# Moving end-of-pipeline elementwise work from the Pool queue to the vector queue: softmax normalisation of the last two tiles and hidden-layer residual split of the last two groups

A Trainium2 kernel in raw Bass, reviewed for correctness before it was run.

## The reference

~~~python
import numpy as np
import jax
import jax.numpy as jnp
def _softmax(x, axis=-1):
    return jax.nn.softmax(x, axis=axis)
def _gelu(x):
    return jax.nn.gelu(x, approximate=True)
def _silu(x):
    return jax.nn.silu(x)
def _sigmoid(x):
    return jax.nn.sigmoid(x)
def _layernorm(x, axis=-1, eps=1e-05):
    m = jnp.mean(x, axis=axis, keepdims=True)
    v = jnp.var(x, axis=axis, keepdims=True)
    return (x - m) / jnp.sqrt(v + eps)
def _scatter_add(tgt, idx, src, axis=0):
    return tgt.at[idx].add(src)
def _segment_sum(src, seg, n):
    return jax.ops.segment_sum(src, seg, n)
kernel_name = 'mk_decoder_postln_d1_seqx_r4_73246c'
def setup_inputs(seed: int=0):
    np.random.seed(seed)
    _w = jnp.asarray
    def _rec_inputs():
        import jax
        import jax.numpy as jnp
        _rk = jax.random.key(seed)
        x = -0.0003929 + 0.9999 * jax.random.normal(jax.random.fold_in(_rk, 1), (4, 1024, 256), jnp.float32)
        _lenS = 1024 - jax.random.randint(jax.random.fold_in(_rk, 7), (4,), 0, max(1, 1024 // 4) + 1, jnp.int32)
        _lenS2 = 77 - jax.random.randint(jax.random.fold_in(_rk, 8), (4,), 0, max(1, 77 // 4) + 1, jnp.int32)
        _ctx_1024P = jax.random.normal(jax.random.fold_in(_rk, 11), (4, 16, 256), jnp.float32)
        _ctx_1024c = jax.random.dirichlet(jax.random.fold_in(_rk, 511), 0.3 * jnp.ones((16,), jnp.float32), (4, 77))
        _ctx_1024t = jnp.einsum('bsk,bkd->bsd', _ctx_1024c, _ctx_1024P)
        _ctx_1024t = _ctx_1024t * jax.lax.rsqrt(jnp.mean(jnp.square(_ctx_1024t)) + 1e-12) * 0.953939
        ctx_1024 = -0.000514642 + 1.00011 * (_ctx_1024t + 0.3 * jax.random.normal(jax.random.fold_in(_rk, 611), (4, 77, 256), jnp.float32))
        _validS = jnp.arange(1024)[None, :] < _lenS[:, None]
        _validS2 = jnp.arange(77)[None, :] < _lenS2[:, None]
        _causal = jnp.tril(jnp.ones((1024, 1024), dtype=bool))
        mask_BxS2_bk0 = jnp.logical_not(jnp.broadcast_to(_validS2[:, :], (4, 77)))
        return (x, ctx_1024, mask_BxS2_bk0)
    x, ctx_1024, mask_BxS2_bk0 = _rec_inputs()
    def _L0_attn_setup():
        import jax, jax.numpy as jnp
        import numpy as np
        H_HEADS = 16
        STATE_N = 64
        def _mamba2_forward(inp, W_logA, b_logA, W_XBC, b_XBC, W_gate, b_gate, W_out, b_out):
            B, T, D = inp.shape
            H, N = (H_HEADS, STATE_N)
            ch = D // H
            x = inp.reshape(B, T, H, ch)
            logA = jnp.einsum('hoc,bthc->btho', W_logA, x)[..., 0] + b_logA[:, 0]
            XBC = jax.nn.silu(jnp.einsum('hoc,bthc->btho', W_XBC, x) + b_XBC)
            X = XBC[..., :ch]
            Bm = XBC[..., ch:ch + N]
            Cm = XBC[..., ch + N:]
            cum = jnp.cumsum(jnp.swapaxes(logA, 1, 2), axis=-1)
            diff = cum[..., :, None] - cum[..., None, :]
            causal = jnp.tril(jnp.ones((T, T), dtype=bool))
            A_ss = jnp.where(causal, jnp.exp(jnp.where(causal, diff, 0.0)), 0.0)
            G = jnp.einsum('bihn,bjhn->bhij', Cm, Bm)
            Y = jnp.einsum('bhij,bjhc->bihc', A_ss * G, X)
            gate = jnp.einsum('hoc,bthc->btho', W_gate, x) + b_gate
            Yg = (gate * Y).reshape(B, T, D)
            return Yg @ W_out.T + b_out
        key = jax.random.key(seed)
        ks = jax.random.split(key, 9)
        B, T, D = (2, 256, 256)
        H, ch, N = (H_HEADS, D // H_HEADS, STATE_N)
        inp = jax.random.normal(ks[0], (B, T, D), dtype=jnp.float32)
        W_logA = jax.random.normal(ks[1], (H, 1, ch), dtype=jnp.float32) * 0.01
        b_logA = jnp.full((H, 1), -0.05, dtype=jnp.float32)
        W_XBC = jax.random.normal(ks[3], (H, ch + 2 * N, ch), dtype=jnp.float32) * (1.0 / np.sqrt(ch))
        b_XBC = jax.random.normal(ks[4], (H, ch + 2 * N), dtype=jnp.float32) * 0.02
        W_gate = jax.random.normal(ks[5], (H, ch, ch), dtype=jnp.float32) * (1.0 / np.sqrt(ch))
        b_gate = jax.random.normal(ks[6], (H, ch), dtype=jnp.float32) * 0.02
        W_out = jax.random.normal(ks[7], (D, D), dtype=jnp.float32) * (1.0 / np.sqrt(D))
        b_out = jax.random.normal(ks[8], (D,), dtype=jnp.float32) * 0.02
        return {'inp': inp, 'W_logA': W_logA, 'b_logA': b_logA, 'W_XBC': W_XBC, 'b_XBC': b_XBC, 'W_gate': W_gate, 'b_gate': b_gate, 'W_out': W_out, 'b_out': b_out}
    _L0_attn_all = _L0_attn_setup()
    _L0_attn_in = {k: v for k, v in _L0_attn_all.items() if k in ('W_logA', 'b_logA', 'W_XBC', 'b_XBC', 'W_gate', 'b_gate', 'W_out', 'b_out')}
    del _L0_attn_all
    def _L0_xattn_setup():
        import jax, jax.numpy as jnp
        import numpy as np
        DIM = 256
        HEADS = 16
        HEAD_DIM = DIM // HEADS
        B, N, S = (4, 1024, 128)
        key = jax.random.key(seed)
        ks = jax.random.split(key, 9)
        scale = DIM ** (-0.5)
        return {'x': jax.random.normal(ks[0], (B, N, DIM), dtype=jnp.float32), 'context': jax.random.normal(ks[1], (B, S, DIM), dtype=jnp.float32), 'context_mask': jax.random.uniform(ks[2], (B, S)) < 0.2, 'q_w': jax.random.normal(ks[3], (DIM, DIM), dtype=jnp.float32) * scale, 'q_b': jnp.zeros((DIM,), dtype=jnp.float32), 'kv_w': jax.random.normal(ks[4], (DIM, 2 * DIM), dtype=jnp.float32) * scale, 'kv_b': jnp.zeros((2 * DIM,), dtype=jnp.float32), 'proj_w': jax.random.normal(ks[5], (DIM, DIM), dtype=jnp.float32) * scale, 'proj_b': jnp.zeros((DIM,), dtype=jnp.float32)}
    _L0_xattn_all = _L0_xattn_setup()
    _L0_xattn_in = {k: v for k, v in _L0_xattn_all.items() if k in ('q_w', 'q_b', 'kv_w', 'kv_b', 'proj_w', 'proj_b')}
    del _L0_xattn_all
    def _L0_ffn_setup():
        import jax, jax.numpy as jnp
        import numpy as np
        HIDDEN = 256
        INTER = 1024
        key = jax.random.key(seed)
        k1, k2, k3, k4, k5 = jax.random.split(key, 5)
        hidden_states = jax.random.normal(k1, (4, 512, HIDDEN), dtype=jnp.float32)
        W1 = jax.random.normal(k2, (HIDDEN, INTER), dtype=jnp.float32) * (1.0 / np.sqrt(HIDDEN))
        b1 = jax.random.normal(k3, (INTER,), dtype=jnp.float32) * 0.02
        W2 = jax.random.normal(k4, (INTER, HIDDEN), dtype=jnp.float32) * (1.0 / np.sqrt(INTER))
        b2 = jax.random.normal(k5, (HIDDEN,), dtype=jnp.float32) * 0.02
        return {'hidden_states': hidden_states, 'W1': W1, 'b1': b1, 'W2': W2, 'b2': b2}
    _L0_ffn_all = _L0_ffn_setup()
    _L0_ffn_in = {k: v for k, v in _L0_ffn_all.items() if k in ('W1', 'b1', 'W2', 'b2')}
    del _L0_ffn_all
    return {'x': x, 'ctx_1024': ctx_1024, 'mask_BxS2_bk0': mask_BxS2_bk0, 'L0_attn_W_logA': _L0_attn_in['W_logA'], 'L0_attn_b_logA': _L0_attn_in['b_logA'], 'L0_attn_W_XBC': _L0_attn_in['W_XBC'], 'L0_attn_b_XBC': _L0_attn_in['b_XBC'], 'L0_attn_W_gate': _L0_attn_in['W_gate'], 'L0_attn_b_gate': _L0_attn_in['b_gate'], 'L0_attn_W_out': _L0_attn_in['W_out'], 'L0_attn_b_out': _L0_attn_in['b_out'], 'L0_xattn_q_w': _L0_xattn_in['q_w'], 'L0_xattn_q_b': _L0_xattn_in['q_b'], 'L0_xattn_kv_w': _L0_xattn_in['kv_w'], 'L0_xattn_kv_b': _L0_xattn_in['kv_b'], 'L0_xattn_proj_w': _L0_xattn_in['proj_w'], 'L0_xattn_proj_b': _L0_xattn_in['proj_b'], 'L0_ffn_W1': _L0_ffn_in['W1'], 'L0_ffn_b1': _L0_ffn_in['b1'], 'L0_ffn_W2': _L0_ffn_in['W2'], 'L0_ffn_b2': _L0_ffn_in['b2']}
def reference(x, ctx_1024, mask_BxS2_bk0, L0_attn_W_logA, L0_attn_b_logA, L0_attn_W_XBC, L0_attn_b_XBC, L0_attn_W_gate, L0_attn_b_gate, L0_attn_W_out, L0_attn_b_out, L0_xattn_q_w, L0_xattn_q_b, L0_xattn_kv_w, L0_xattn_kv_b, L0_xattn_proj_w, L0_xattn_proj_b, L0_ffn_W1, L0_ffn_b1, L0_ffn_W2, L0_ffn_b2):
    import jax
    import jax.numpy as jnp
    def _L0_attn_ref(inp, W_logA, b_logA, W_XBC, b_XBC, W_gate, b_gate, W_out, b_out):
        import jax, jax.numpy as jnp
        import numpy as np
        H_HEADS = 16
        STATE_N = 64
        def _mamba2_forward(inp, W_logA, b_logA, W_XBC, b_XBC, W_gate, b_gate, W_out, b_out):
            B, T, D = inp.shape
            H, N = (H_HEADS, STATE_N)
            ch = D // H
            x = inp.reshape(B, T, H, ch)
            logA = jnp.einsum('hoc,bthc->btho', W_logA, x)[..., 0] + b_logA[:, 0]
            XBC = jax.nn.silu(jnp.einsum('hoc,bthc->btho', W_XBC, x) + b_XBC)
            X = XBC[..., :ch]
            Bm = XBC[..., ch:ch + N]
            Cm = XBC[..., ch + N:]
            cum = jnp.cumsum(jnp.swapaxes(logA, 1, 2), axis=-1)
            diff = cum[..., :, None] - cum[..., None, :]
            causal = jnp.tril(jnp.ones((T, T), dtype=bool))
            A_ss = jnp.where(causal, jnp.exp(jnp.where(causal, diff, 0.0)), 0.0)
            G = jnp.einsum('bihn,bjhn->bhij', Cm, Bm)
            Y = jnp.einsum('bhij,bjhc->bihc', A_ss * G, X)
            gate = jnp.einsum('hoc,bthc->btho', W_gate, x) + b_gate
            Yg = (gate * Y).reshape(B, T, D)
            return Yg @ W_out.T + b_out
        return _mamba2_forward(inp, W_logA, b_logA, W_XBC, b_XBC, W_gate, b_gate, W_out, b_out)
    def _L0_xattn_ref(x, context, context_mask, q_w, q_b, kv_w, kv_b, proj_w, proj_b):
        import jax, jax.numpy as jnp
        import numpy as np
        DIM = 256
        HEADS = 16
        HEAD_DIM = DIM // HEADS
        B, N, S = (4, 1024, 128)
        b, n, c = x.shape
        s = context.shape[1]
        h, d = (HEADS, HEAD_DIM)
        scale = d ** (-0.5)
        q = (x @ q_w + q_b).reshape(b, n, h, d)
        kv = (context @ kv_w + kv_b).reshape(b, s, 2, h, d)
        k = kv[:, :, 0]
        v = kv[:, :, 1]
        attn = jnp.einsum('bnhd,bshd->bhns', q, k) * scale
        attn = jnp.where(context_mask[:, None, None, :], -jnp.inf, attn)
        attn = jax.nn.softmax(attn, axis=-1)
        out = jnp.einsum('bhns,bshd->bnhd', attn, v).reshape(b, n, c)
        return out @ proj_w + proj_b
    def _L0_ffn_ref(hidden_states, W1, b1, W2, b2):
        import jax, jax.numpy as jnp
        import numpy as np
        HIDDEN = 256
        INTER = 1024
        h = jax.nn.relu(jnp.einsum('bsh,hi->bsi', hidden_states, W1) + b1)
        return jnp.einsum('bsi,ih->bsh', h, W2) + b2
    x = _layernorm(x + _L0_attn_ref(x, L0_attn_W_logA, L0_attn_b_logA, L0_attn_W_XBC, L0_attn_b_XBC, L0_attn_W_gate, L0_attn_b_gate, L0_attn_W_out, L0_attn_b_out), axis=-1)
    x = _layernorm(x + _L0_xattn_ref(x, ctx_1024, mask_BxS2_bk0, L0_xattn_q_w, L0_xattn_q_b, L0_xattn_kv_w, L0_xattn_kv_b, L0_xattn_proj_w, L0_xattn_proj_b), axis=-1)
    x = _layernorm(x + _L0_ffn_ref(x, L0_ffn_W1, L0_ffn_b1, L0_ffn_W2, L0_ffn_b2), axis=-1)
    return x
_drawn_inputs = setup_inputs
def setup_inputs(seed=0):
    import zlib
    import numpy as np
    out = dict(_drawn_inputs(seed))
    spreads = {'L0_attn_b_logA': (-0.05000000074505806, 0.2),
     'L0_xattn_q_b': (0.0, 0.428),
     'L0_xattn_kv_b': (0.0, 0.1),
     'L0_xattn_proj_b': (0.0, 0.1)}
    factors = {'L0_attn_b_gate': 3.478, 'L0_attn_b_out': 58.526, 'L0_ffn_b1': 4.927, 'L0_ffn_b2': 3.525}
    for name, (base, spread) in spreads.items():
        noise = np.random.default_rng([zlib.crc32(name.encode()), seed]).standard_normal(out[name].shape)
        drawn = base * np.exp(spread * noise) if base else spread * noise
        out[name] = jnp.asarray(drawn.astype(out[name].dtype))
    for name, factor in factors.items():
        out[name] = (out[name] * factor).astype(out[name].dtype)
    return out
~~~

## The kernel before

This version passed the check below.

Parts that the change does not touch are left out, as marked.

~~~python
from contextlib import ExitStack
import numpy as np
import concourse.bass as bass
from concourse import mybir
F = mybir.dt.float32
R = mybir.dt.float32r
U8 = mybir.dt.uint8
ALU = mybir.AluOpType
ACT = mybir.ActivationFunctionType
AX = mybir.AxisListType.X
B, T, D, H, CH, NS, S = 4, 1024, 256, 16, 16, 64, 77
NT = B * T // 128
GT = 2
NG = NT // GT
TPB = T // 128
WT = 162
NEG = -1.0e30
EPS = 1e-5
SCALE = 0.25
HS = 8 * S
NBLK = 10
HP = 640
GW = 128 * GT
DMA = 16
KD = 10
SLOTS = range(-2, NT + 9)
# ... lines 27 to 34 left out
PV = list(pv_blocks())
# ... lines 36 to 41 left out
VP = list(v_blocks())
VC = -(-len(VP) // 4)
def is_tile(n):
    return 0 <= n < NT
def is_group(g):
    return 0 <= g < NG
def is_turned(n):
    return 0 <= n < NT - GT
def is_last(n):
    return NT - GT <= n < NT
def first(n):
# ... lines 53 to 80 left out
def build(nc, a, out):
    ctx = ExitStack()
    with ctx:
        def sb(name, shape, dt=F):
            return ctx.enter_context(nc.sbuf_tensor(name, shape, dt))
        def sem(name):
            return ctx.enter_context(nc.semaphore("s_" + name))
        d1 = nc.dram_tensor("turn_x1", (2, 4, 32, 4, 64), F, kind="Internal").ap()
        d2 = nc.dram_tensor("turn_x2", (2, 4, 32, 4, 64), F, kind="Internal").ap()
        d3 = nc.dram_tensor("turn_p", (2, 4, 32, 4, 320), F, kind="Internal").ap()
        psum = [ctx.enter_context(nc.psum_tensor(f"bank{i}", [128, 512], F)) for i in range(8)]
# ... lines 92 to 116 left out
        DL = sb("DL", [128, 2, 128], R)
        RB = sb("RB", [128, 2, 512], R)
        E = sb("E", [128, 4, 2, 4, 128])
# ... lines 120 to 122 left out
        ST = sb("ST", [128, 2, 128])
# ... lines 124 to 129 left out
        P = sb("P", [128, 2, HP])
        TP = sb("TP", [128, 4, NBLK, 32])
        PT = sb("PT", [128, 4, NBLK, 32])
# ... lines 133 to 140 left out
        mx = sb("mx", [128, 2, 16])
        rc = sb("rc", [128, 2, 16])
        st = sb("st", [128, 3, 2, 10])
        wbc = wbg[:, 0:4, :].rearrange("p (h k) m -> p h k m", h=2)
# ... lines 145 to 180 left out
        q_mm, q_T = sem("q_mm"), sem("q_T")
        s_mm, s_max, s_sub, p_exp, p_sum, p_rcp, p_norm = (
            sem("s_mm"), sem("s_max"), sem("s_sub"), sem("p_exp"), sem("p_sum"), sem("p_rcp"), sem("p_norm"))
        x2_put, p_put = (sem("x2_put0"), sem("x2_put1")), (sem("p_put0"), sem("p_put1"))
        p_zero, p_flip, pT, pv_mm, o_T, proj_mm = (
# ... lines 186 to 196 left out
        def _(eng):
# ... lines 198 to 218 left out
            def bc(g, kind):
                if not is_group(g):
                    return
                k = 2 * g + kind
# ... lines 223 to 250 left out
            def ecum(n):
                if not is_tile(n) or first(n):
                    return
                bk = b_ec[n] = banks.take(pe, ec_exp, not_first(n))
# ... lines 255 to 297 left out
            def inter(n):
                if not is_tile(n) or first(n):
                    return
                g = n // GT
# ... lines 302 to 309 left out
            def state_in(n):
                if not is_tile(n) or final(n):
                    return
                bk = b_state[n] = banks.take(pe, state, not_final(n))
# ... lines 314 to 321 left out
            def state_turn(n):
                if not is_tile(n) or final(n):
                    return
                bk = b_sT[n] = banks.take(pe, state_T, 2 * not_final(n))
# ... lines 326 to 339 left out
            def x1_turn(n):
                if not is_last(n):
                    return
                bk = b_turn["x1", n] = banks.take(pe, x1T, DMA * (n + 1))
# ... lines 344 to 348 left out
            def p_turn(n):
                if not is_last(n):
                    return
                for c in range(3):
                    b_turn["p", n, c] = banks.take(pe, pT, DMA * (n + 1))
                for m in range(NBLK):
                    pe.wait_ge(p_norm, 4 * n + 2 * (m // 5) + 2)
                    i = eng.transpose(b_turn["p", n, m // 4][:, 128 * (m % 4):128 * (m % 4) + 128],
                                      P[:, m // 5, 128 * (m % 5):128 * (m % 5) + 128], ident)
                    if m % 4 == 3 or m == NBLK - 1:
                        i.then_inc(p_turned, 1)
            def x2_turn(n):
                if not is_last(n):
                    return
                bk = b_turn["x2", n] = banks.take(pe, x2T, DMA * (n + 1))
# ... lines 364 to 377 left out
            def score(n):
# ... lines 379 to 383 left out
                for q in range(4):
                    eng.matmul(b_s[n, q][:, 0:4 * S], onesr[32 * q:32 * q + 1, :], mr[32 * q:32 * q + 1, n // TPB, :].unsqueeze(1).to_broadcast([1, 2, 2 * S]),
                               start=True, stop=False)
                pe.wait_ge(k_diag, 4)
# ... lines 388 to 414 left out
            def ffn1(g, ms):
                if not is_group(g):
                    return
                pe.wait_ge(w_lo, 2)
# ... lines 419 to 436 left out
            def warm(k):
                bk = banks.take(pe, warm_mm, k + 1)
                pe.wait_ge(ones, 1)
                for _ in range(8):
                    i = eng.matmul(bk[:, 0:512], onesr[:, :], onesr[:, :].unsqueeze(1).to_broadcast([128, 4, 128]),
                                   start=True, stop=True)
                i.then_inc(warm_mm, 1)
# ... lines 444 to 511 left out
        def _(eng):
# ... lines 513 to 533 left out
            def bc(g, kind):
                if not is_group(g):
                    return
                k, dst = 2 * g + kind, (Cc if kind else Bc)
# ... lines 538 to 553 left out
            def ecum(n):
                if not is_tile(n) or first(n):
                    return
                act.wait_ge(y_dec, not_first(n - 2))
# ... lines 558 to 571 left out
            def state_turn(n):
                if not is_tile(n) or final(n):
                    return
                act.wait_ge(s_zero, 1)
# ... lines 576 to 581 left out
            def x1_turn(n):
                if not is_last(n):
                    return
                act.wait_ge(q_mm, n)
# ... lines 586 to 588 left out
            def p_turn(n):
                if not is_last(n):
                    return
                act.wait_ge(pv_mm, n)
# ... lines 593 to 598 left out
            def x2_turn(n):
                if not is_last(n):
                    return
                act.wait_ge(u_lo, n)
# ... lines 603 to 632 left out
            def hidden(g, ms):
                if not is_group(g):
                    return
                act.wait_ge(w_lo, 4)
# ... lines 637 to 664 left out
        def _(eng):
            dve = Waits(eng)
            def start():
# ... lines 668 to 672 left out
                eng.scalar_tensor_tensor(out=tokb[:, :], in0=tokb[:, :].bitcast(F), scalar=negb, in1=tokraw,
                                         op0=ALU.mult, op1=ALU.add).then_inc(tokb_lo, 1)
                eng.memset(Xt[:, :, :, :], 0.0).then_inc(x_zero, 1)
            def start_rows():
# ... lines 677 to 680 left out
            def start_mask():
                eng.memset(P[:, 1, HS:HP], 0.0).then_inc(p_zero, 1)
                eng.memset(one_s, 1.0).then_inc(kv_one, 1)
                dve.wait_ge(ld_kv, 3 * DMA)
                eng.tensor_scalar(valid[:, :], mcol[:, :], -1.0, 1.0, ALU.mult, ALU.add).then_inc(kv_valid, 1)
                for b in range(B):
                    eng.tensor_scalar(mr[:, b, :].rearrange("p (h s) -> p h s", s=S),
                                      mrow[:, b * S:(b + 1) * S].unsqueeze(1).to_broadcast([128, 2, S]), NEG, None,
                                      ALU.mult).then_inc(mask_row, 1)
            def keys():
                bk = b_kv["n"]
                dve.wait_ge(n_valid, 1)
                eng.reciprocal(nval[:, :], bk[0:S, 0:B]).then_inc(v_norm, 1)
                dve.wait_ge(v_norm, 1)
                eng.tensor_tensor(nval[:, :], bk[0:S, 0:B], nval[:, :], ALU.mult).then_inc(v_norm, 1)
                dve.wait_ge(v_norm, 2)
                eng.tensor_tensor(valid[:, :], valid[:, :], nval[:, :], ALU.mult).then_inc(v_norm, 1)
                for m in range(2):
                    dve.wait_ge(k_mm, m + 1)
                    for r in range(2):
                        eng.tensor_scalar(kbd[:, :, m, r, :], b_kv["k", m][:, 0:B * S].rearrange("p (b s) -> p b s", s=S),
                                          kbc[:, m:m + 1], par[:, r:r + 1], ALU.add, ALU.mult).then_inc(k_diag, 1)
            def values():
                for b in range(B):
                    dve.wait_ge(v_mm, b + 1)
                    eng.tensor_tensor(vt[:, b, :, :], b_kv["v", b][0:S, 0:256].rearrange("p (h c) -> p h c", c=16),
                                      bv.rearrange("p (h c) -> p h c", c=16), ALU.add).then_inc(v_bias, 1)
                dve.wait_ge(v_norm, 3)
                for b in range(B):
                    dve.wait_ge(v_bias, b + 1)
                    eng.tensor_scalar(vt[:, b, :, :], vt[:, b, :, :], valid[:, b:b + 1], None,
                                      ALU.mult).then_inc(v_ready, 1)
            def log_a(n):
                if not is_tile(n):
                    return
                dve.wait_ge(ld_cmat, DMA)
                dve.wait_ge(cum_mm, n)
                for q in range(4):
                    v = b_tok[n, q][:, 0:2 * WT].rearrange("p (a c) -> p a c", c=WT)
                    to = la.rearrange("p (a r k) -> p a r k", a=2, r=2)[:, :, :, q:q + 5:4]
                    dve.wait_ge(tok_silu, 4 * n + q + 1)
                    eng.tensor_copy(to, v[:, :, 160:162].unsqueeze(3).to_broadcast([128, 2, 2, 2])).then_inc(la_cp, 1)
            def cum_rest(n):
                if not is_tile(n):
                    return
                dve.wait_ge(ld_cst, DMA)
                dve.wait_ge(cum_hi, n + 1)
                eng.scalar_tensor_tensor(out=DL[:, n % 2, :], in0=DL[:, n % 2, :].bitcast(F), scalar=negl,
                                         in1=b_cum[n][:, 0:128], op0=ALU.mult, op1=ALU.add).then_inc(cum_lo, 1)
            def a_times_g(n, u):
                if not is_tile(n):
                    return
                h = 2 * n + u
                for r in range(2):
                    dve.wait_ge(g_mm, 2 * h + r + 1)
                    dve.wait_ge(causal, 2 * h + r + 1)
                    eng.tensor_tensor(E[:, h % 4, r, :, :], b_g[n, u, r][:, :].rearrange("p (h t) -> p h t", h=4),
                                      E[:, h % 4, r, :, :], ALU.mult).then_inc(ag, 1)
            def y_decay(n):
                if not is_tile(n) or first(n):
                    return
                dve.wait_ge(wout_mm, n - 1)
                dve.wait_ge(ec_exp, not_first(n))
                dve.wait_ge(inter_mm, not_first(n))
                eng.tensor_tensor(yT[:, n % 2, :], b_inter[n][:, 0:256], ec[:, n % 2, :], ALU.mult).then_inc(y_dec, 1)
            def y_out(n):
                if not is_tile(n):
                    return
                yt = yT[:, n % 2, :]
                dve.wait_ge(y_mm, n + 1)
                if first(n):
                    dve.wait_ge(wout_mm, n - 1)
                    eng.tensor_copy(yt, b_y[n][:, 0:256]).then_inc(y_sum, 1)
                else:
                    dve.wait_ge(y_dec, not_first(n))
                    eng.tensor_tensor(yt, b_y[n][:, 0:256], yt, ALU.add).then_inc(y_sum, 1)
                dve.wait_ge(ld_cst, DMA)
                dve.wait_ge(gate_mm, n + 1)
                dve.wait_ge(y_sum, n + 1)
                for h in range(2):
                    c = slice(128 * h, 128 * h + 128)
                    i = eng.scalar_tensor_tensor(out=yT[:, n % 2, c], in0=b_gate[n][:, c], scalar=gbc[:, h:h + 1],
                                                 in1=yT[:, n % 2, c], op0=ALU.add, op1=ALU.mult)
                i.then_inc(y_gate, 1)
            def state_add(n):
                if not is_tile(n) or final(n):
                    return
                bk = b_state[n]
                dve.wait_ge(sT_mm, not_final(n - 1))
                dve.wait_ge(state_mm, not_final(n))
                if first(n):
                    eng.tensor_copy(ST[:, :, :], halves(bk[:, 0:256])).then_inc(state, 1)
                else:
                    dve.wait_ge(ec_exp, not_first(n))
                    for m in range(2):
                        i = eng.scalar_tensor_tensor(
                            out=ST[:, m, :], in0=ST[:, m, :], scalar=ec[:, n % 2, 128 * m + 127:128 * m + 128],
                            in1=bk[:, 128 * m:128 * m + 128], op0=ALU.mult, op1=ALU.add)
                    i.then_inc(state, 1)
            def norm_stats(k, n, bk, resid, r):
                s_ = st[:, k, n % 2, :]
                dve.wait_ge(ln_out[k], n - 1)
                eng.tensor_tensor(r, bk[:, 0:256], resid, ALU.add).then_inc(ln_add[k], 1)
                dve.wait_ge(ln_add[k], n + 1)
                eng.bn_stats(s_[:, 0:6], r).then_inc(ln_stats[k], 1)
                dve.wait_ge(ln_stats[k], n + 1)
                eng.bn_aggr(s_[:, 6:8], s_[:, 0:6]).then_inc(ln_aggr[k], 1)
            def norm_out(k, n, r):
                s_ = st[:, k, n % 2, :]
                dve.wait_ge(ln_rstd[k], n + 1)
                eng.tensor_scalar(r, r, s_[:, 6:7], s_[:, 9:10], ALU.subtract, ALU.mult).then_inc(ln_out[k], 1)
            def ln1_stats(n):
                if not is_tile(n):
                    return
                dve.wait_ge(x2_put[n % 2], 4 * DMA * (n // 2 - 1))
                dve.wait_ge(x_bias, n + 1)
                dve.wait_ge(wout_mm, n + 1)
                norm_stats(0, n, b_wout[n], xr[:, n % 2, :], x1[:, n % 4, :])
            def ln1_out(n):
                if is_tile(n):
                    norm_out(0, n, x1[:, n % 4, :])
            def x1_blocks(n):
                if not is_turned(n):
                    return
                dve.wait_ge(ln_out[0], n + 1)
                eng.transpose(xr[:, n % 2, :].rearrange("p (j a b) -> p a j b", j=4, a=2),
                              x1[:, n % 4, :].rearrange("p (a j b) -> p a j b", j=4, a=2)).then_inc(x1_flip, 1)
            def ln2_stats(n):
                if not is_tile(n):
                    return
                dve.wait_ge(ln_add[2], n - 4)
                dve.wait_ge(x1b, n + 1)
                dve.wait_ge(proj_mm, n + 1)
                norm_stats(1, n, b_proj[n], x1[:, n % 4, :], x2[:, n % 5, :])
            def ln2_out(n):
                if is_tile(n):
                    norm_out(1, n, x2[:, n % 5, :])
            def x2_blocks(n):
                if not is_turned(n):
                    return
                dve.wait_ge(ln_out[1], n + 1)
                eng.transpose(x1[:, n % 4, :].rearrange("p (j a b) -> p a j b", j=4, a=2),
                              x2[:, n % 5, :].rearrange("p (a j b) -> p a j b", j=4, a=2)).then_inc(x2_flip, 1)
            def ln3_stats(n):
                if not is_tile(n):
                    return
                dve.wait_ge(store[n % 2], DMA * (n // 2))
                dve.wait_ge(x2b, n + 1)
                dve.wait_ge(ffn2_mm, n + 1)
                norm_stats(2, n, b_ffn2[n], x2[:, n % 5, :], res[:, n % 2, :])
            def ln3_out(n):
                if is_tile(n):
                    norm_out(2, n, res[:, n % 2, :])
            def h_last(g, j):
                if g != NG - 1:
                    return
                dve.wait_ge(ffn2_mm, GT * g)
                dve.wait_ge(h_top, 4 * g + j + 1)
                eng.tensor_tensor(hl[:, 2 * j:2 * j + 2, :], hr[:, j % 2, :, :], hh[:, 2 * j:2 * j + 2, :].bitcast(F),
                                  ALU.subtract).then_inc(h_rest, 1)
            def u_last(n):
                if not is_last(n):
                    return
                k = slice(4 * (n % GT), 4 * (n % GT) + 4)
                dve.wait_ge(ffn1_mm, 8 * (n // GT))
                dve.wait_ge(u_hi, n + 1)
                eng.tensor_tensor(ul[:, k, :, :], xu[:, :, :, :], uh[:, k, :, :].bitcast(F),
                                  ALU.subtract).then_inc(u_lo, 1)
            def soft_sub(n, qs):
                if not is_tile(n):
                    return
                dve.wait_ge(v_bias, B)
                dve.wait_ge(p_flip, 2 * min(n, NT - GT))
                dve.wait_ge(p_turned, 3 * (n - NT + GT))
                for q in qs:
                    v = b_s[n, q][:, 0:4 * S].rearrange("p (h s) -> p h s", s=S)
                    m_ = mx[:, n % 2, 4 * q:4 * q + 4]
                    dve.wait_ge(s_mm, 4 * n + q + 1)
                    eng.tensor_reduce(m_, v, AX, ALU.max).then_inc(s_max, 1)
                    dve.wait_ge(s_max, 4 * n + q + 1)
                    eng.tensor_tensor(P[:, q // 2, 4 * S * (q % 2):4 * S * (q % 2) + 4 * S].rearrange("p (h s) -> p h s", s=S), v,
                                      m_.unsqueeze(2).to_broadcast([128, 4, S]), ALU.subtract).then_inc(s_sub, 1)
            def soft_sum(n):
                if not is_tile(n):
                    return
                dve.wait_ge(p_norm, 4 * (n - 1))
                dve.wait_ge(p_exp, n + 1)
                eng.tensor_reduce(rc[:, n % 2, :].rearrange("p (a h) -> p a h", a=2),
                                  P[:, :, 0:HS].rearrange("p a (h s) -> p a h s", s=S), AX,
                                  ALU.add).then_inc(p_sum, 1)
                dve.wait_ge(p_sum, n + 1)
                eng.reciprocal(rc[:, n % 2, :], rc[:, n % 2, :]).then_inc(p_rcp, 1)
            def p_blocks(n, u):
                if not is_turned(n):
                    return
                dve.wait_ge(p_zero, 1)
                dve.wait_ge(v_mm, B)
                if n:
                    dve.wait_ge(p_put[(n - 1) % 2], 4 * DMA * ((n - 1) // 2 + 1))
                dve.wait_ge(p_norm, 4 * n + 2 * u + 2)
                eng.transpose(TP[:, :, 5 * u:5 * u + 5, :].rearrange("p j m b -> p m j b"),
                              P[:, u, :].rearrange("p (m j b) -> p m j b", m=5, j=4)).then_inc(p_flip, 1)
            start()
            start_rows()
            for t in SLOTS:
                odd = t % 2
                log_a(t + 2)
                a_times_g(t, 0)
                y_decay(t)
                y_out(t - 1)
                p_blocks(t - 3, 1)
                if odd:
                    ln3_stats(t - 9)
                cum_rest(t + 2)
                ln1_stats(t - 1)
                if odd:
                    ln3_out(t - 9)
                ln1_out(t - 1)
                x1_blocks(t - 1)
                if t == 0:
                    start_mask()
                    keys()
                    values()
                ln2_stats(t - 4)
                soft_sub(t - 2, range(0, 2))
                soft_sub(t - 2, range(2, 4))
                a_times_g(t, 1)
                state_add(t)
                ln2_out(t - 4)
                x2_blocks(t - 4)
                soft_sum(t - 2)
                if odd:
                    ln3_stats(t - 8)
                    ln3_out(t - 8)
                p_blocks(t - 2, 0)
                u_last(t - 6)
                if not odd:
                    h_last((t - 8) // 2, 0)
                    h_last((t - 8) // 2, 1)
                    h_last((t - 8) // 2, 2)
                    h_last((t - 8) // 2, 3)
        @block.gpsimd
        def _(eng):
            pool = Waits(eng)
            def x_resid(n):
                if not is_tile(n):
                    return
                pool.wait_ge(ld_b, DMA)
                pool.wait_ge(ld_xr[n % 2], DMA * (n // 2 + 1))
                eng.tensor_tensor(xr[:, n % 2, :], xr[:, n % 2, :], bo, ALU.add).then_inc(x_bias, 1)
            def decay(n, u):
                if not is_tile(n):
                    return
                h = 2 * n + u
                pool.wait_ge(decay_exp, 2 * h + 2)
                if not final(n):
                    pool.wait_ge(tok_silu, 4 * n + 4)
                    pool.wait_ge(state_mm, not_final(n - 2))
                    eng.tensor_tensor(
                        Xd[:, n % 2, :].rearrange("p (q a r c) -> p q a r c", q=4, a=2, r=2)[:, :, u, :, :],
                        Xt[:, n % 4, :, :].rearrange("p (q a) (k c) -> p q a k c", a=2, c=16)[:, :, u, 0:3:2, :],
                        E[:, h % 4, :, :, 127].rearrange("p r q -> p q r").unsqueeze(3).to_broadcast([128, 4, 2, 16]),
                        ALU.mult).then_inc(xd, 1)
                for r in range(2):
                    eng.affine_select(out=E[:, h % 4, r, :, 0:127], in_=E[:, h % 4, r, :, 0:127], compare_op=ALU.is_ge,
                                      fill=0.0, base=0, pattern=[[0, 4], [1, 127]], channel_multiplier=-1).then_inc(causal, 1)
            def rstd(k, n):
                if not is_tile(n):
                    return
                s_ = st[:, k, n % 2, :]
                pool.wait_ge(ld_cst, DMA)
                pool.wait_ge(ln_aggr[k], n + 1)
                eng.tensor_scalar(s_[:, 8:9], s_[:, 7:8], EPS, None, ALU.add).then_inc(ln_eps[k], 1)
                pool.wait_ge(ln_eps[k], n + 1)
                eng.tensor_tensor(s_[:, 9:10], s_[:, 8:9], mhalf, ALU.pow).then_inc(ln_rstd[k], 1)
            def ln1_rstd(n):
                rstd(0, n)
            def ln2_rstd(n):
                rstd(1, n)
            def ln3_rstd(n):
                rstd(2, n)
            def x1_bias(n):
                if not is_tile(n):
                    return
                pool.wait_ge(x1_flip, n + 1)
                eng.tensor_tensor(x1[:, n % 4, :], x1[:, n % 4, :], bp, ALU.add).then_inc(x1b, 1)
            def x2_bias(n):
                if not is_tile(n):
                    return
                pool.wait_ge(x2_flip, n + 1)
                eng.tensor_tensor(x2[:, n % 5, :], x2[:, n % 5, :], b2, ALU.add).then_inc(x2b, 1)
            def soft_norm(n, js):
                if not is_tile(n):
                    return
                pool.wait_ge(p_rcp, n + 1)
                for j in js:
                    v = P[:, j // 2, 4 * S * (j % 2):4 * S * (j % 2) + 4 * S].rearrange("p (h s) -> p h s", s=S)
                    eng.tensor_tensor(v, v, rc[:, n % 2, 4 * j:4 * j + 4].unsqueeze(2).to_broadcast([128, 4, S]),
                                      ALU.mult).then_inc(p_norm, 1)
            def split_w(c):
                pool.wait_ge(ld_w1, DMA * (c + 1))
                dst = (w1h[:, c, :], w1l[:, c, :]) if c < 2 else (
                    w2h[:, 4 * c - 8:4 * c - 4, :].rearrange("p a b -> p (a b)"),
                    w2l[:, 4 * c - 8:4 * c - 4, :].rearrange("p a b -> p (a b)"))
                eng.tensor_copy(dst[0], wraw).then_inc(w_hi, 1)
                pool.wait_ge(w_hi, c + 1)
                eng.tensor_tensor(dst[1], wraw, dst[0].bitcast(F), ALU.subtract).then_inc(w_lo, 1)
            def h_hi(g, j):
                if not is_group(g):
                    return
                pool.wait_ge(ffn2_mm, GT * g)
                pool.wait_ge(relu, 8 * g + 2 * j + 2)
                eng.tensor_copy(hh[:, 2 * j:2 * j + 2, :], hr[:, j % 2, :, :]).then_inc(h_top, 1)
            def h_low(g, j):
                if not is_group(g) or g == NG - 1:
                    return
                pool.wait_ge(ffn2_mm, GT * g)
                pool.wait_ge(h_top, 4 * g + j + 1)
                eng.tensor_tensor(hl[:, 2 * j:2 * j + 2, :], hr[:, j % 2, :, :], hh[:, 2 * j:2 * j + 2, :].bitcast(F),
                                  ALU.subtract).then_inc(h_rest, 1)
            def u_rest(n):
                if not is_turned(n):
                    return
                k = slice(4 * (n % GT), 4 * (n % GT) + 4)
                pool.wait_ge(ffn1_mm, 8 * (n // GT))
                pool.wait_ge(u_hi, n + 1)
                eng.tensor_tensor(ul[:, k, :, :], xu[:, :, :, :], uh[:, k, :, :].bitcast(F),
                                  ALU.subtract).then_inc(u_lo, 1)
            eng.memset(St[:, :, :, :, :], 0.0).then_inc(s_zero, 1)
            eng.memset(vb[:, :, :, :, :], 0.0).then_inc(v_zero, 1)
            for t in SLOTS:
                odd = t % 2
                decay(t, 1)
                soft_norm(t - 3, range(2, 4))
                if not odd:
                    h_hi((t - 8) // 2, 0)
                    h_low((t - 8) // 2, 0)
                    h_hi((t - 8) // 2, 1)
                    h_low((t - 8) // 2, 1)
                if odd:
                    ln3_rstd(t - 9)
                ln1_rstd(t - 1)
                x_resid(t)
                decay(t + 1, 0)
                ln2_rstd(t - 4)
                if not odd:
                    h_hi((t - 8) // 2, 2)
                    h_low((t - 8) // 2, 2)
                    h_hi((t - 8) // 2, 3)
                    h_low((t - 8) // 2, 3)
                if t == 1:
                    split_w(0)
                if t == 2:
                    split_w(1)
                if t == 3:
                    split_w(2)
                if t == 4:
                    split_w(3)
                soft_norm(t - 2, range(0, 2))
                if odd:
                    ln3_rstd(t - 8)
                u_rest(t - 6)
                x1_bias(t - 1)
                x2_bias(t - 5)
        @block.sync
        def _(eng):
            sp = Waits(eng)
            def load_x(g):
                if not is_group(g) or g < 2:
                    return
                sp.wait_ge(tok_mm, 4 * GT * (g - 2))
                sp.wait_ge(gate_mm, GT * (g - 2))
                sp.wait_ge(bc_mm, 8 * (g - 2))
                eng.dma_start(xT[:, g % 3, :, :], a["xT"][:, :, GW * g:GW * g + GW]).then_inc(ld_x[g % 3], DMA)
            def start():
                eng.dma_start(wtok[:, :, :], a["wtok"]).then_inc(ld_tok, DMA)
                eng.dma_start(tokraw, a["tokb"]).then_inc(ld_tok, DMA)
                eng.dma_start(cmat[:, :], a["cmat"]).then_inc(ld_cmat, DMA)
                eng.dma_start(rbind, a["rbind"]).then_inc(ld_rb, DMA)
                eng.dma_start(wbg[:, :, :], a["wbg"]).then_inc(ld_wbg, DMA)
                eng.dma_start(xT[:, 1, :, :], a["xT"][:, :, GW:2 * GW]).then_inc(ld_x[1], DMA)
            def start_kv():
                eng.dma_start(kvw, a["kvw"]).then_inc(ld_kv, DMA)
                eng.dma_start(ctxbv, a["ctxbv"]).then_inc(ld_kv, DMA)
                eng.dma_start(mask[:, :], a["mask"]).then_inc(ld_kv, DMA)
            def start_weights():
                eng.dma_start(w3[:, :, :, :], a["w3"]).then_inc(ld_w, DMA)
                eng.dma_start(b3[:, :, :], a["b3"]).then_inc(ld_b, DMA)
            def load_w(c):
                sp.wait_ge(w_lo, c)
                src = a["w1"][:, c, :] if c < 2 else a["w2"][:, 4 * c - 8:4 * c - 4, :].rearrange("p a b -> p (a b)")
                eng.dma_start(wraw, src).then_inc(ld_w1, DMA)
            def stack_v(c):
                sp.wait_ge(v_zero, 1)
                sp.wait_ge(v_ready, B)
                for j, m, h, r0, r1 in VP[VC * c:VC * c + VC]:
                    eng.dma_start(vb[r0 - 128 * m:r1 - 128 * m, j, :, :, 16 * (h % 2):16 * (h % 2) + 16],
                                  vt[r0 - S * h:r1 - S * h, :, h:h + 9:8, :]).then_inc(v_stack, DMA)
            def load_resid(n):
                if not is_tile(n):
                    return
                sp.wait_ge(x1_put[n % 2], 4 * DMA * (n // 2))
                eng.dma_start(xr[:, n % 2, :], a["x"][128 * n:128 * n + 128, :]).then_inc(ld_xr[n % 2], DMA)
            def rows(n):
                if not is_tile(n):
                    return
                sp.wait_ge(rb_init, 2)
                sp.wait_ge(diff_mm, 4 * (n - 1))
                sp.wait_ge(cum_lo, n + 1)
                for k in range(4):
                    eng.dma_start(RB[32 * k + 8:32 * k + 10, n % 2, :].rearrange("p (h t) -> p h t", h=4).bitcast(F),
                                  DL[32 * k:32 * k + 8, n % 2, :].bitcast(F)).then_inc(cum_rows[n % 2], DMA)
            def put_x1(n):
                if not is_turned(n):
                    return
                sp.wait_ge(x1T, DMA * (n - 1))
                sp.wait_ge(x1_flip, n + 1)
                for i in range(4):
                    eng.dma_start(d1[n % 2, :, :, i, :].rearrange("j a c -> a j c"),
                                  xr[32 * i:32 * i + 32, n % 2, :].rearrange("p (j c) -> p j c", j=4)).then_inc(x1_put[n % 2], DMA)
            def get_x1(n):
                if not is_turned(n):
                    return
                sp.wait_ge(q_mm, n)
                sp.wait_ge(x1_put[n % 2], 4 * DMA * (n // 2 + 1))
                eng.dma_start(tT[:, :, :, :].rearrange("p i h b -> p (i h b)"),
                              d1[n % 2].rearrange("j a i c -> (j a) (i c)")).then_inc(x1T, DMA)
            def put_x2(n):
                if not is_turned(n):
                    return
                sp.wait_ge(x2T, DMA * (n - 1))
                sp.wait_ge(x2_flip, n + 1)
                for i in range(4):
                    eng.dma_start(d2[n % 2, :, :, i, :].rearrange("j a c -> a j c"),
                                  x1[32 * i:32 * i + 32, n % 4, :].rearrange("p (j c) -> p j c", j=4)).then_inc(x2_put[n % 2], DMA)
            def get_x2(n):
                if not is_turned(n):
                    return
                sp.wait_ge(u_lo, n)
                sp.wait_ge(x2_put[n % 2], 4 * DMA * (n // 2 + 1))
                eng.dma_start(xu[:, :, :, :].rearrange("p i h b -> p (i h b)"),
                              d2[n % 2].rearrange("j a i c -> (j a) (i c)")).then_inc(x2T, DMA)
            def put_p(n):
                if not is_turned(n):
                    return
                sp.wait_ge(pT, DMA * (n - 1))
                sp.wait_ge(p_flip, 2 * n + 2)
                for i in range(4):
                    eng.dma_start(d3[n % 2, :, :, i, :].rearrange("j a c -> a j c"),
                                  TP[32 * i:32 * i + 32, :, :, :].rearrange("p j m b -> p j (m b)")).then_inc(p_put[n % 2], DMA)
            def get_p(n):
                if not is_turned(n):
                    return
                sp.wait_ge(v_mm, B)
                sp.wait_ge(pv_mm, n)
                sp.wait_ge(p_put[n % 2], 4 * DMA * (n // 2 + 1))
                eng.dma_start(PT[:, :, :, :].rearrange("p i m b -> p (i m b)"),
                              d3[n % 2].rearrange("j a i c -> (j a) (i c)")).then_inc(pT, DMA)
            def store_out(n):
                if not is_tile(n):
# ... lines 1141 to 1176 left out
def kernel(x, ctx_1024, mask_BxS2_bk0, L0_attn_W_logA, L0_attn_b_logA, L0_attn_W_XBC, L0_attn_b_XBC,
# ... lines 1178 to 1183 left out
    A = np.asarray
# ... lines 1185 to 1253 left out
    for name, v in arrays.items():
        v = np.ascontiguousarray(v)
        maps[f"in_{name}"] = v
        aps[name] = nc.dram_tensor(f"in_{name}", v.shape, mybir.dt.from_np(v.dtype), kind="ExternalInput").ap()
    out = nc.dram_tensor("out_0", (B * T, D), F, kind="ExternalOutput").ap()
# ... lines 1259 to 1262 left out
~~~

## The change

Near the end of the pipeline the vector engine has little left to do while Pool is on the critical path. The change therefore normalises the probabilities of the last two tiles on the vector engine (`n_last`), straight after `soft_sum`. It also gives the vector engine the low part of the hidden activations for the last two groups instead of only the last one (`h_last`). `u_last` is issued after `h_last`, the order in which Pool already handled the corresponding steps. Pool's `soft_norm` and `h_low` shrink to match, so each semaphore keeps its old total.

~~~diff
--- before.py
+++ after.py
@@ -831,14 +831,22 @@
             def ln3_out(n):
                 if is_tile(n):
                     norm_out(2, n, res[:, n % 2, :])
             def h_last(g, j):
-                if g != NG - 1:
+                if not NG - 2 <= g < NG:
                     return
                 dve.wait_ge(ffn2_mm, GT * g)
                 dve.wait_ge(h_top, 4 * g + j + 1)
                 eng.tensor_tensor(hl[:, 2 * j:2 * j + 2, :], hr[:, j % 2, :, :], hh[:, 2 * j:2 * j + 2, :].bitcast(F),
                                   ALU.subtract).then_inc(h_rest, 1)
+            def n_last(n, js):
+                if not is_last(n):
+                    return
+                dve.wait_ge(p_rcp, n + 1)
+                for j in js:
+                    v = P[:, j // 2, 4 * S * (j % 2):4 * S * (j % 2) + 4 * S].rearrange("p (h s) -> p h s", s=S)
+                    eng.tensor_tensor(v, v, rc[:, n % 2, 4 * j:4 * j + 4].unsqueeze(2).to_broadcast([128, 4, S]),
+                                      ALU.mult).then_inc(p_norm, 1)
             def u_last(n):
                 if not is_last(n):
                     return
                 k = slice(4 * (n % GT), 4 * (n % GT) + 4)
@@ -908,18 +916,20 @@
                 state_add(t)
                 ln2_out(t - 4)
                 x2_blocks(t - 4)
                 soft_sum(t - 2)
+                n_last(t - 2, range(0, 2))
+                n_last(t - 2, range(2, 4))
                 if odd:
                     ln3_stats(t - 8)
                     ln3_out(t - 8)
                 p_blocks(t - 2, 0)
-                u_last(t - 6)
                 if not odd:
                     h_last((t - 8) // 2, 0)
                     h_last((t - 8) // 2, 1)
                     h_last((t - 8) // 2, 2)
                     h_last((t - 8) // 2, 3)
+                u_last(t - 6)
         @block.gpsimd
         def _(eng):
             pool = Waits(eng)
             def x_resid(n):
@@ -969,9 +979,9 @@
                     return
                 pool.wait_ge(x2_flip, n + 1)
                 eng.tensor_tensor(x2[:, n % 5, :], x2[:, n % 5, :], b2, ALU.add).then_inc(x2b, 1)
             def soft_norm(n, js):
-                if not is_tile(n):
+                if not is_turned(n):
                     return
                 pool.wait_ge(p_rcp, n + 1)
                 for j in js:
                     v = P[:, j // 2, 4 * S * (j % 2):4 * S * (j % 2) + 4 * S].rearrange("p (h s) -> p h s", s=S)
@@ -991,9 +1001,9 @@
                 pool.wait_ge(ffn2_mm, GT * g)
                 pool.wait_ge(relu, 8 * g + 2 * j + 2)
                 eng.tensor_copy(hh[:, 2 * j:2 * j + 2, :], hr[:, j % 2, :, :]).then_inc(h_top, 1)
             def h_low(g, j):
-                if not is_group(g) or g == NG - 1:
+                if not 0 <= g < NG - 2:
                     return
                 pool.wait_ge(ffn2_mm, GT * g)
                 pool.wait_ge(h_top, 4 * g + j + 1)
                 eng.tensor_tensor(hl[:, 2 * j:2 * j + 2, :], hr[:, j % 2, :, :], hh[:, 2 * j:2 * j + 2, :].bitcast(F),
~~~

## The check

The check is the build for the chip, then a run in the instruction-level simulator with its race detector on. The run must end, and the outputs must be finite and agree with the reference within bounds. The ways it can end:

A. it passes
B. a data race: two accesses to the same memory (SBUF, PSUM or DRAM) that nothing orders, a PSUM bank conflict among them
C. a semaphore race: a wait that different increments can meet, or an increment or clear that is not ordered with a wait and can change what the wait sees
D. deadlock or hang: instructions wait on each other for ever, whether the build finds the cycle, the simulator stops, or the run times out
E. NaN or inf turns up in an output or on the way
F. wrong values: finite, but they differ from the reference by more than the check allows
G. a read of memory that was never written or still holds another tile's data, or an access out of bounds
H. the build refuses the kernel: no space, an operand or instruction that the hardware rules do not allow, or a check of the builder such as low-precision accumulation
I. the chip stops the program with an error

## The review, before the run

Constants: NT = 32, NG = 16, and slots run from -2 to 40. `is_last` means n = 30 and 31. `h_last` now covers g = 14 at slot 36 and g = 15 at slot 38.

**Coverage and counts**
- `soft_norm` now stops at n = 29, giving 120 increments of `p_norm`. `n_last` adds 4 for each of n = 30 and 31, so the total is still 128.
- `h_low` covers g = 0..13 (56 increments of `h_rest`) and `h_last` adds 8, so the total is still 64. No group is missed or done twice.

**`p_norm` now has two producers**
- The vector engine must not increment while Pool still owes increments for tile 29.
- At slot 32 the vector queue first runs `p_blocks(29, 1)`, which waits for `4 * n + 2 * u + 2` = 120. That is every Pool increment.
- `n_last(30)` comes later in the same in-order queue, so the two producers are ordered.
- PE's `p_turn` waits for 122/124 and then 126/128. The vector engine emits j = 0,1 (`P[:, 0]`) before j = 2,3 (`P[:, 1]`), which matches `m // 5`.

**`P` and `rc`**
- `n_last` waits on `p_rcp` n+1. The reciprocal waited on `p_sum`, and `soft_sum` waited on `p_exp`, so same-engine reads after writes are covered by semaphores.
- `soft_sub(31)` overwrites `P` only after `p_turned` 3. PE's transposes of tile 30 waited for `p_norm` 124, so that overwrite is ordered after `n_last(30)`.
- `soft_sum(31)` writes `rc[:, 1]`, last read by Pool for tile 29. Its wait of 120 covers that. `n_last(30)` reads `rc[:, 0]`.

**`h_rest`, `hl`, `hh`, `hr`**
- `h_last(14, j)` waits for `ffn2_mm` 28. The second FFN matmuls of group 13 consume all of that group's `hl`, so Pool's 56 increments and writes precede any from the vector engine.
- `h_top` `4 * g + j + 1` orders `hh` and, through Pool's `relu` wait, `hr`.
- `h_hi(15)` overwrites `hh` only after `ffn2_mm` 30, hence after group 14's `hl` has been produced and consumed.
- ScalarE's reuse of the two `hr` slots is not shown. It already has to wait for the low-part reader, and group 15 already used the vector engine in that role.

**Deadlock: the least trusted place**
- At slot 36 the vector queue runs `h_last(14, 0..3)` and then `u_last(30)`. So `u_lo` 31 now depends on all of `relu` for group 14.
- ScalarE's `x2_turn(31)` waits for `u_lo` 31. If it stood before any of `hidden(14, …)` in ScalarE's queue, there would be a cycle. That order is in the omitted lines.
- Evidence against a cycle: Pool already runs `h_hi`/`h_low(g, 3)` before `u_rest(2g+2)` in the same slot, so the schedule supports this order in steady state.
- `x2_turn(31)` must also follow the step that signals `u_hi` 31. `u_last(30)` already needed all of group 14's first FFN matmuls through `ffn1_mm` 120.
- The old order would be the suspect one. ScalarE needs `h_rest` 57 to refill `hr[0]` for j = 2, and that increment would then sit behind `u_last(30)`. The move removes that risk.
- The vector queue's slot 35 adds little. Pool's `ln2_rstd(31)` and `ln3_rstd(27)` already precede `h_hi(14, 0)`, so most of that dependency existed. Only `ln3_out(27)` is new, and its `ln_rstd` input is already produced there.
- `n_last(30)` and `n_last(31)` depend on nothing later. They produce `p_norm` earlier in program order than Pool did.

**Legality and numerics**
- `n_last` uses SBUF fp32 operands starting at partition 0, writes in place with identical patterns, and reads a step-0 broadcast that Pool also used. `h_last` already existed in the same form.
- The arithmetic is the same multiply and subtract. There are no new buffers, banks or uninitialised bytes.

Chances: A 84%, B 3%, C 3%, D 7%, E 0.5%, F 1%, G 0.5%, H 0.5%, I 0.5%.

Forecast: A

## The result

The version passed the check.

## An earlier try

An earlier version of this change deadlocked:

~~~text
DeadlockException: Deadlock detected!
simulate(): machine quiescent with 52 timeline(s) still parked — deadlock:
  core 0 I-11876: parked on SemWait { wait: SyncWait { sync_type: semaphore, id: 196, ant_name: Some("s_u_hi"), wait_mode: sem_ge_imm, wait_value: Some(31), wait_reg: None }, receive_overhead_ns: 7 }
  core 0 I-11878: parked on DeviceAcquire { device: Engine { engine: DVE, component: WAIT_STAGE }, role: OTHER, parts: DeviceParts { mask: 65535, mode: 0 } }
  core 0 I-11880: parked on DeviceAcquire { device: Engine { engine: DVE, component: WAIT_STAGE }, role: OTHER, parts: DeviceParts { mask: 65535, mode: 0 } }
  core 0 I-11882: parked on DeviceAcquire { device: Engine { engine: DVE, component: WAIT_STAGE }, role: OTHER, parts: DeviceParts { mask: 65535, mode: 0 } }
  core 0 I-11884: parked on DeviceAcquire { device: Engine { engine: DVE, component: WAIT_STAGE }, role: OTHER, parts: DeviceParts { mask: 65535, mode: 0 } }
  core 0 I-11887: parked on DeviceAcquire { device: Engine { engine: DVE, component: WAIT_STAGE }, role: OTHER, parts: DeviceParts { mask: 65535, mode: 0 } }
[cut]
~~~

From that version to this one:

~~~diff
--- before.py
+++ after.py
@@ -917,24 +917,24 @@
                 ln2_out(t - 4)
                 x2_blocks(t - 4)
                 soft_sum(t - 2)
                 n_last(t - 2, range(0, 2))
                 n_last(t - 2, range(2, 4))
                 if odd:
                     ln3_stats(t - 8)
                     ln3_out(t - 8)
                 p_blocks(t - 2, 0)
-                u_last(t - 6)
                 if not odd:
                     h_last((t - 8) // 2, 0)
                     h_last((t - 8) // 2, 1)
                     h_last((t - 8) // 2, 2)
                     h_last((t - 8) // 2, 3)
+                u_last(t - 6)
         @block.gpsimd
         def _(eng):
             pool = Waits(eng)
             def x_resid(n):
                 if not is_tile(n):
                     return
                 pool.wait_ge(ld_b, DMA)
                 pool.wait_ge(ld_xr[n % 2], DMA * (n // 2 + 1))
                 eng.tensor_tensor(xr[:, n % 2, :], xr[:, n % 2, :], bo, ALU.add).then_inc(x_bias, 1)
~~~

## Which parts matter

Each of these was run through the same check:

- the change without its part at lines 835 to 835 (from `if g != NG - 1:`) of the kernel before: deadlocked ("DeadlockException: Deadlock detected! / simulate(): machine quiescent with 48 timeline(s) still parked — deadlock: /   core 0 I-11876: parked on SemWait { wait: SyncWait { sync_type: semaphore, id: 196, ant_name: Some("s_u_hi"), wait_mode: sem_ge_imm, wait_value: Some(31), wait_reg: None }, receive_overhead_ns: 7 }")
- the change without its part at lines 912 to 912 (from `if odd:`) of the kernel before: deadlocked ("DeadlockException: Deadlock detected! / simulate(): machine quiescent with 31 timeline(s) still parked — deadlock: /   core 0 I-11789: parked on SemWait { wait: SyncWait { sync_type: semaphore, id: 193, ant_name: Some("s_p_turned"), wait_mode: sem_ge_imm, wait_value: Some(3), wait_reg: None }, receive_overhead_ns: 11 }")

## Why

**The order of `h_last` and `u_last`.** This was the riskiest place, and three runs bear on it.

`u_last(t - 6)` handles n = 30 at t = 36, where `h_last((t - 8) // 2, …)` handles g = 14. Both sit on the vector queue.

- In the earlier try, `u_last(30)` came first in code and `h_last(14, 0..3)` came after it. The run parked on `s_u_hi` with wait value 31, which is `u_hi, n + 1` for n = 30.
- With the `h_last` guard left at `if g != NG - 1:`, neither engine makes group 14's `hl`. The run parked on the same wait, at the same printed instruction, I-11876.

What the two runs share is that no `h_rest` increment of group 14 can precede `u_last(30)`. In the passing version all four precede it. So `u_hi` 31 depends, directly or through other queues, on group 14's `h_rest`. In the earlier try the waiter `u_last(30)` stood ahead of its own provider in one in-order queue.

The likely link is `hr[:, j % 2, :, :]`. It has two slots, so the relu for j = 2 must wait until the low part for j = 0 has been read. The ScalarE lines that would show this are left out.

The order was harmless in the kernel before. There `h_last` acted only for g = 15, at t = 38, where `u_last(32)` returns at once. Widening the guard made it matter.

**`p_norm` with two producers.** Pool stops after n = 29, at 120 increments. At t = 32 the vector queue passes `dve.wait_ge(p_norm, 4 * n + 2 * u + 2)` in `p_blocks(29, 1)`, which is 120. `n_last(30)` comes later in the same queue. The totals 122 to 128 that `p_turn` waits for can then come only from `n_last`.

With the `n_last` calls left out, `p_norm` stays at 120. The first `p_norm` total that `p_turn(30)` on PE waits for is 122, so it never signals `p_turned`. `soft_sub(31)` on the vector queue then waits for `3 * (n - NT + GT)` = 3, and the run parked on exactly `s_p_turned` with value 3.

**`P` and `rc`.** `n_last(n)` waits for `dve.wait_ge(p_rcp, n + 1)`, after the sum and reciprocal. `soft_sub(31)` may overwrite `P` only after `p_turned` 3, and the transposes of tile 30 waited for `p_norm` 122 and 124. `soft_sum(31)` overwrites `rc[:, 1]` after `p_norm` 120, which covers Pool's read for tile 29.

If `n_last` ran j = 2 or 3 before j = 0 or 1, `p_turn` could transpose a half of `P` not yet normalised, since it counts two increments per half. Not run.

**`h_rest` with two producers.** Pool makes 56 increments for g = 0..13 and the vector engine 8. `h_last(14, j)` waits for `ffn2_mm` 28, so group 13's second matmuls are done first. Had Pool's `h_low` kept group 14 as well, both engines would write the same `hl` and increment `h_rest` for it. Not run.

**Not settled.** The evidence does not show which of `h_rest` 57 to 60 `u_hi` 31 needs, or which queues carry the dependency. The lines that increment `u_hi`, fill `hr` and read `hl` are left out. It also does not show whether the change is faster.

## On a chip

The simulator pass does not show what the move costs in time. The Trainium skill's SBUF page says that a vector instruction with two SBUF inputs contends with a GpSimd instruction that reads SBUF, and the `tensor_tensor` calls in `n_last` and `h_last` have two SBUF inputs. Both inputs of `n_last` start at partition 0, and so do those of `h_last` if `hr` and `hh`, whose declarations are left out, start there; then neither call has the inputs in different start quadrants with which the VectorE page's hang condition begins. Nothing shown is a run on a chip.

## The review in hindsight

The forecast was right. The deciding step was the one on order: "that increment would then sit behind `u_last(30)`. The move removes that risk." The earlier try deadlocked with exactly that order, at `u_hi` 31. The comparison with Pool, which runs `h_low(g, 3)` before `u_rest(2g+2)` in the same slot, was sound support from visible code.

The `p_norm` argument, that `p_blocks(29, 1)` waits for 120 before `n_last(30)`, also holds. The run without the `n_last` calls shows that those increments are needed.

One inference was worded as fact: "ScalarE needs `h_rest` 57 to refill `hr[0]` for j = 2". The ScalarE wait is left out, as the review itself had noted for the reuse of the `hr` slots. The two slots in `hr[:, j % 2, :, :]` make it likely, but the runs show only that `u_hi` 31 depends on group 14's `h_rest`, not on which increment or through which queue.

"The old order would be the suspect one" holds for the widened guard. In the kernel before, that order never mattered, because `h_last` and `u_last` never both acted in one slot.

## What to carry to other kernels

When a step moves to another engine's in-order queue, check every wait that now stands ahead of it there, and whether that wait depends on the moved step's own increment. A call order that was harmless while one guard returned early can deadlock once the guard is widened, so list which calls act in each slot before and after. When a semaphore gets a second producer, add up both shares against the final waits and, where a wait takes a partial count that either producer's increments could meet, find the wait that places the first producer's last increment before the second producer's first.
